# A change to a kernel

A Trainium2 kernel in raw Bass. Each change is traced through the code before it is run; then its result is given, and at the end why.

## The inputs

From the reference program:

~~~python
kernel_name = 'mk_decoder_postln_d2_seqx_r8_8e0897'
~~~

The reference program's inputs, by name, type and shape:

~~~text
x: float32 [4, 256, 256]
ctx_512: float32 [4, 512, 64]
L0_attn_Wq: float32 [256, 256]
L0_attn_Wk: float32 [256, 256]
L0_attn_Wv: float32 [256, 256]
L0_attn_Wo: float32 [256, 256]
L0_xattn_Wq: float32 [2048, 256]
L0_xattn_w_kc_q: float32 [16, 128, 192]
L0_xattn_w_kc_kv: float32 [16, 128, 64]
L0_xattn_W_qr: float32 [16, 192, 64]
L0_xattn_W_kr: float32 [16, 64, 64]
L0_xattn_Wo: float32 [256, 2048]
L0_ffn_gate_w: float32 [8, 256]
L0_ffn_w13: float32 [8, 512, 256]
L0_ffn_w2: float32 [8, 256, 256]
L0_ffn_sw1: float32 [256, 256]
L0_ffn_sw2: float32 [256, 256]
L0_ffn_sw3: float32 [256, 256]
L0_ffn_expert_bias: float32 [8]
L1_attn_w_qkv: float32 [768, 256]
L1_attn_q_norm_w: float32 [256]
L1_attn_k_norm_w: float32 [256]
L1_attn_w_o: float32 [256, 256]
L1_xattn_Wq: float32 [2048, 256]
L1_xattn_w_kc_q: float32 [16, 128, 192]
L1_xattn_w_kc_kv: float32 [16, 128, 64]
L1_xattn_W_qr: float32 [16, 192, 64]
L1_xattn_W_kr: float32 [16, 64, 64]
L1_xattn_Wo: float32 [256, 2048]
L1_ffn_gate_w: float32 [32, 256]
L1_ffn_Wg: float32 [32, 256, 96]
L1_ffn_Wu: float32 [32, 256, 96]
L1_ffn_Wd: float32 [32, 96, 256]
L1_ffn_cWg: float32 [16, 256, 128]
L1_ffn_cWu: float32 [16, 256, 128]
L1_ffn_cWd: float32 [16, 128, 256]
~~~

## The kernel

This version passes the check below. Parts that the changes do not touch are left out, as marked.

~~~python
from contextlib import ExitStack
import numpy as np
import concourse.bass as bass
from concourse import mybir
F32 = mybir.dt.float32
F32R = mybir.dt.float32r
BF16 = mybir.dt.bfloat16
I32 = mybir.dt.int32
U32 = mybir.dt.uint32
ALU = mybir.AluOpType
ACT = mybir.ActivationFunctionType
AX = mybir.AxisListType
P = 128
B, S, D = 4, 256, 256
NT = B * S // P
DC = D // P
# ... lines 17 to 21 left out
E0, HID = 8, 256
# ... lines 23 to 35 left out
def program(nc, a, out):
    ctx = ExitStack()
    with ctx:
        rounded_buffers = {}
        def rat(kb, n):
            if (kb, n) not in rounded_buffers:
                with nc.sbuf_tensor(f"below_rounded{len(rounded_buffers)}", [P, int(kb * 256)], F32), \
                        nc.sbuf_tensor(f"rounded_at_{int(kb * 1024)}_{n}", [P, n], F32R) as t:
                    rounded_buffers[kb, n] = t[:, :]
            return rounded_buffers[kb, n]
        with nc.sbuf_tensor("mem", [P, 53120], F32) as mem:
            pass
        pp = [ctx.enter_context(nc.psum_tensor(f"ps{i}", [P, 1024], F32)) for i in range(4)]
        ps = [pp[i // 2][:, i % 2 * 512:(i % 2 + 1) * 512] for i in range(8)]
        def sem(name):
            return ctx.enter_context(nc.semaphore(name))
        def at(kb, n, dt=F32, pattern=None, **k):
            words = n if dt != BF16 else n // 2
            v = mem[:, int(kb * 256):int(kb * 256) + words]
            v = v if dt == F32 else v.bitcast(dt)
            return v.rearrange(pattern, **k) if pattern else v
# ... lines 57 to 63 left out
        KH, KL = ([rat(kb + 2 * b, L) for b in range(B)] for kb in (32, 192))
        QS = [rat(40 + 2 * h, B * S // 2) for h in range(H)]
        PW = at(72, NPAIR * D, pattern="p (g n) -> p g n", g=NPAIR)
        PR = [at(kb, L) for kb in (80, 82, 84, 86, 200, 202)]
        SB = [[1, 2, 7], [0, 1, 2, 7]]
        CT = [at(kb, NPAIR * B * S, pattern="p (g s) -> p g s", g=NPAIR) for kb in (136, 136)]
# ... lines 70 to 105 left out
        q_a, q_c, q_d = sem("q_exponents"), sem("q_rounded"), sem("q_clipped")
# ... lines 107 to 109 left out
        f_up, f_silu, f_sh = sem("f_shared_psum"), sem("f_shared_silu"), sem("f_shared_ready")
        f_mr, f_mr_ev, f_qt, f_qt_ev = sem("f_mask_psum"), sem("f_mask_ready"), sem("f_tokT_psum"), sem("f_tokT_ready")
        f_qm, f_h, f_hs, f_hh = sem("f_masked_ready"), sem("f_hidden_psum"), sem("f_hidden_silu"), sem("f_hidden_ready")
# ... lines 113 to 151 left out
        T1a = at(88, H * DK, pattern="p (h d) -> p h d", h=H)
        T1b = at(92, H * DK, pattern="p (h d) -> p h d", h=H)
        T2 = at(96, H * DK, pattern="p (h d) -> p h d", h=H)
        T2T = at(80, NPAIR * K, pattern="p (g k) -> p g k", g=NPAIR)
        NWT = at(56, NPAIR * D, pattern="p (g n) -> p g n", g=NPAIR)
        kvraw = at(192, B * KC * DK, pattern="p (n d) -> p n d", d=DK)
        kvtmp = at(196, B * KC * DK, pattern="p (n d) -> p n d", d=DK)
        kvtab = at(188, 2 * KC * DK, pattern="p (a k d) -> p a k d", a=2, k=KC)
        FOLDS0, FOLDS1 = 20, 28
        NW8, EARLY8 = 24, 8
        raww = [at(176, 512), at(178, 512), col(512)]
        expw = [at(172, 512), at(174, 512)]
        rndw = [at(188 + i, 512, BF16) for i in range(4)]
        late8 = [at(kb, 512, BF16) for kb in [120 + i for i in range(16)]]
        rawa, expa, rnda = [at(152, 512), at(154, 512)], [at(156, 512), at(158, 512)], [at(82, 512, BF16), at(83, 512, BF16)]
        w13T = at(104, DC * E0 * 2 * HID, BF16, "p (c n) -> p c n", c=DC)
        w2T = at(120, 2 * E0 * D, BF16, "p (c n) -> p c n", c=2)
        mrow = at(40, 2 * E0 * B * S, BF16, "p (m s) -> p m s", m=2 * E0)
        q8 = at(72, 2 * NT * D, BF16, "p (s t d) -> p s t d", s=4, t=4)
        qT8 = at(94, 2 * DC * B * S, BF16, "p (s c t) -> p s c t", s=4, c=DC)
        shT = at(86, 2 * B * S, pattern="p (m s) -> p m s", m=2)
        QM = [at(160 + 16 * i, E0 * DC * 512, BF16, "p (e c s) -> p e c s", e=E0, c=DC) for i in range(2)]
        HM = [at(kb, E0 * DC * 512, BF16, "p (e c s) -> p e c s", e=E0, c=DC) for kb in (136, 160, 176, 104)]
        sw2T = at(192, 2 * D, pattern="p (c n) -> p c n", c=2)
# ... lines 176 to 181 stand in the diff
        blkP = [col(16) for _ in range(2)]
        limita = [col(3 * 16).rearrange("p (v b) -> p v b", v=3) for _ in range(2)]
        limitw = [ps[0][:, 48 * i:48 * i + 48].rearrange("p (v b) -> p v b", v=3) for i in range(2)]
        limit_of = col(3)
        score0, choice0 = (col(NT * E0).rearrange("p (t e) -> p t e", e=E0) for _ in range(2))
        max0 = col(NT * 8).rearrange("p (t e) -> p t e", e=8)
        idx0 = col(NT * 8).bitcast(U32).rearrange("p (t e) -> p t e", e=8)
        pick0 = col(NT * 4).rearrange("p (t k) -> p t k", k=4)
        hot0 = col(2 * NT * E0).rearrange("p (j t e) -> p j t e", j=2, t=NT)
        hot0b = col(NT * E0).bitcast(BF16).rearrange("p (j t e) -> p j t e", j=2, t=NT)
        prod0 = col(2 * NT * E0).rearrange("p (j t e) -> p j t e", j=2, t=NT)
        top0 = col(2 * NT).rearrange("p (j t) -> p j t", j=2)
        den0 = col(NT)
        wqkv = at(128, DC * 3 * D, pattern="p (c n) -> p c n", c=DC)
        wo1 = [at(kb, 2 * D, pattern="p (c n) -> p c n", c=2) for kb in (134, 202)]
        nw1 = at(198, 2 * D, pattern="p (a n) -> p a n", a=2)
        rope1 = at(201.5, 2 * 2 * HD1, pattern="p (a q d) -> p a q d", a=2, q=2)
        mask1, maskb = at(200, 3 * P), at(162, 3 * P, BF16)
        QK1 = [at(144 + 4 * i, 2 * NH1 * 32, pattern="p (h d) -> p h d", d=32) for i in range(2)]
        qS, kS = ([at(kb + 4 * b, 4 * S, pattern="p (c s) -> p c s", c=4) for b in range(B)] for kb in (40, 56))
        V1 = [at(104 + 2 * t, 2 * D, pattern="p (h v d) -> p h v d", h=NH1, v=2) for t in range(NT)]
        V1pad = at(104, NT * 2 * D, pattern="p (h v d) -> p h v d", v=2, d=HD1)[:, :, 1, :]
        junk, rb = at(138, 512), at(136, 512)
        qh, ra = [at(kb, 512) for kb in (120, 122)], at(124, 512)
        pr1 = [at(120 + 2 * i, 512) for i in range(6)]
        PT1 = [at(kb, 512) for kb in (132, 136, 138, 140)]
# ... lines 208 to 237 left out
        iota_tile, before_e, of_expert = cst[0:E1, 336:400], cst[0:E1, 400:432], cst[0:E1, 432:436]
        region = cst[:, 436:468]
        ones = at(206.75, P)
        onesb = at(207.25, P, BF16)
        rows1 = at(24, 8 * ROW, pattern="p (i d) -> p i d", i=8)
        xT1 = at(33, 2 * D, pattern="p (i c s) -> p i c s", i=2, c=DC)
        sg1, ab1 = (at(kb, 2 * 256, pattern="p (i n) -> p i n", i=2) for kb in (35, 37))
        aT2 = at(39, 2 * 256, pattern="p (i v s) -> p i v s", i=2, v=2)
        y1 = at(41, 4 * D, pattern="p (i d) -> p i d", i=4)
        where = at(45, 3 * 64).bitcast(I32).rearrange("p (k i) -> p k i", k=3)
        of_tile = at(46, 64)
        hit, wt1 = at(46.5, 16, pattern="p (i k) -> p i k", i=4), at(46.75, 4)
        lg1, score1, rw1, rank1 = (at(kb, NT * E1, pattern="p (t e) -> p t e", e=E1) for kb in (47, 48, 49, 60))
        hot1, prod1 = (at(kb, NT * K1 * E1, pattern="p (t j e) -> p t j e", j=K1, e=E1) for kb in (50, 54))
        mask4 = at(58, NT * E1, BF16, "p (t e) -> p t e", e=E1)
        max1 = at(58.5, NT * 8, pattern="p (t e) -> p t e", e=8)
        idx1 = at(58.75, NT * 8).bitcast(U32).rearrange("p (t e) -> p t e", e=8)
        red1, den1 = at(59, NT), at(59.25, NT)
        posf = at(59.5, NT * K1, pattern="p (t j) -> p t j", j=K1)
        pos = at(59.75, NT * K1).bitcast(I32).rearrange("p (t j) -> p t j", j=K1)
        counts, tiles_of, start_of, end_of, shift_of = (at(61 + 0.125 * i, 1) for i in range(5))
        from_start, from_end, inside = (at(62 + 0.25 * i, 64) for i in range(3))
        table = at(63, 4 * 64, pattern="p (k i) -> p k i", k=4)
# ... lines 261 to 266 stand in the diff
                return copy(T1a[:, k::2, :], src[:, :].rearrange("p (h d) -> p h d", d=DK))
            if k < 4:
                return copy(T1b[0:64, k - 2::2, :], src[0:64, :].rearrange("p (h d) -> p h d", d=DK))
            if k < 6:
                return copy(T2T[:, 4 * (k - 4):4 * (k - 4) + 4, :], src[:, :].rearrange("p (g k) -> p g k", k=K))
            if k < 8:
                return copy(T2[:, 8 * (k - 6):8 * (k - 6) + 8, :], src[:, :].rearrange("p (h d) -> p h d", d=DK))
            if k < 12:
                return copy(NWT[:, 2 * (k - 8):2 * (k - 8) + 2, :], src[:, :].rearrange("p (g n) -> p g n", g=2))
            if k < 16:
                return copy(NW[:, :, (k - 12) * D:(k - 11) * D].rearrange("p c (g n) -> p g c n", g=2),
                            src[:, :].rearrange("p (g c n) -> p g c n", g=2, c=DC))
            return copy(PW[:, 2 * (k - 16):2 * (k - 16) + 2, :], src[:, :].rearrange("p (g n) -> p g n", g=2))
        @block.sync
        def _(sp):
            def blocks_of(v):
                return v.rearrange("(k p) d -> p k d", p=P)
            load(sp, "xT", XT, a["xT"])
            load(sp, "a0qk", wqk, a["a0_wqk"])
            load(sp, "a0v", wv0, a["a0_wv"])
            load(sp, "x", XW, a["x"])
            load(sp, "ident", ident, a["ident"])
# ... lines 289 to 300 left out
            for k in range(NW8):
                if k >= 3:
                    sp.wait_ge(q_c, k - 2)
# ... lines 304 to 306 left out
                if k == EARLY8:
                    sp.wait_ge(ld["route"], 80)
                    sp.dma_start(blocks_of(sums[0])[:, NT:NT + 1, :], empty_row[:, 0:D].unsqueeze(1)).then_inc(s_fill, 16)
                    sp.dma_start(blocks_of(sums[1]), empty_row[:, 0:D].unsqueeze(1).to_broadcast([P, NT + 1, D])).then_inc(s_fill, 16)
                sp.dma_start(raww[k % 3], a["f0_w"][:, k, :]).then_inc(raw_ld[k % 3], 16)
                if k >= EARLY8:
                    b0, b1 = 17 * (k - EARLY8), min(17 * (k - EARLY8) + 17, DUMMY + 1)
                    sp.dma_start(blocks_of(slots)[:, b0:b1, :], empty_row.unsqueeze(1).to_broadcast([P, b1 - b0, ROW])).then_inc(s_fill, 16)
# ... lines 315 to 319 left out
            sp.wait_ge(f_wt_ev, NW8 // 2)
            sp.wait_ge(f_wt, NW8 // 2)
            sp.wait_ge(f_up, 4)
# ... lines 323 to 368 left out
        def _(pe):
# ... lines 370 to 616 left out
            def experts_layer0():
                pe.wait_ge(xT_ready, 2 * NT)
                pe.wait_ge(q_d, NW8)
                for f in range(EARLY8 // 2, NW8 // 2):
                    weights_turned(f, ps[4 + f % 2], late8[2 * f - EARLY8:2 * f - EARLY8 + 2], f - 1)
                pe.wait_ge(f_hot, 1)
                for f in range(4 * E0):
                    j, e, h = f // (2 * E0), f // 2 % E0, f % 2
                    if f < 2:
                        pe.wait_ge(f_wt_ev, NW8 // 2)
                    if f >= 2:
                        pe.wait_ge(f_mr_ev, f - 1)
                    for t in range(4):
                        hot = hot0b[:, j, 4 * h + t, e:e + 1].to_broadcast([P, P])
                        mm = pe.matmul(ps[4 + f % 2][:, t * P:(t + 1) * P], hot, identb, start=True, stop=True)
                    mm.then_inc(f_mr, 1)
                def token_transposes(s):
                    pe.wait_ge(q_d, NW8 + 2 * s + 2)
                    if s >= 2:
                        pe.wait_ge(f_qt_ev, s - 1)
                    dst = ps[6 + s % 2][:, :].bitcast(BF16).rearrange("p (c t) -> p c t", c=DC)
                    for t in range(4):
                        for c in range(DC):
                            mm = pe.transpose(dst[:, c, t * P:(t + 1) * P], q8[:, s, t, c * P:(c + 1) * P], identb)
# ... lines 641 to 657 stand in the diff
                        pe.wait_ge(f_qt_ev, 4)
                    if s >= 2:
                        pe.wait_ge(f_ht_ev, s - 1)
                    dst = ps[6 + s % 2][:, :].bitcast(BF16).rearrange("p (c t) -> p c t", c=DC)
                    for t in range(4):
                        for c in range(2):
# ... lines 664 to 685 stand in the diff
            def experts_layer0_out(t, bank):
                pe.wait_ge(f_hm, 2 * (t // 4) + 2)
                if t == 0:
                    pe.wait_ge(f_sh, 4)
                for c in range(2):
                    pe.matmul(bank, shT[:, c, t * P:(t + 1) * P], sw2T[:, c, :], start=c == 0, stop=False)
                for j in range(2):
                    for e in range(E0):
                        for c in range(2):
                            mm = pe.matmul(bank, HM[2 * (t // 4) + j][:, e, c, (t % 4) * P:(t % 4 + 1) * P],
                                           w2T[:, c, e * D:(e + 1) * D], start=False, stop=j == c == 1 and e == E0 - 1)
                return mm
            def window_attention():
                pe.wait_ge(ld["a1w"], 48)
                def transposes(t):
                    pe.wait_ge(a1_qp, t + 1)
                    if t >= 2:
                        pe.wait_ge(a1_tev, t - 1)
                        pe.wait_ge(a1_tev_d, t - 1)
                    for a2 in range(2):
                        for c in range(4):
                            mm = pe.transpose(ps[4 + 2 * (t % 2) + a2][:, c * P:(c + 1) * P],
                                              QK1[t % 2][:, 16 * a2 + 4 * c:16 * a2 + 4 * c + 4, :].rearrange("p h d -> p (h d)"), ident)
# ... lines 709 to 729 left out
                for m in range(PAIRS1 + 3):
                    if m < PAIRS1:
# ... lines 732 to 740 left out
                        for hh in [0] * (KEEP_FIRST if m < 3 else KEEP) + [0, 1]:
                            pe.matmul(ps[2 * (m % 2) + hh], identb, mask.unsqueeze(1).to_broadcast([P, g, 512 // g]), start=True, stop=False,
# ... lines 743 to 933 left out
            output_and_layernorm(1, cross_attention_out(0), (lambda t: ps[0][:, t * E0:(t + 1) * E0], gate0, f_log, NT))
# ... lines 935 to 948 left out
        def _(dve):
            def step(ins):
                link(dve, dve_step, "dve", ins)
            def output_and_layernorm(n):
                def normalise(t):
                    g = NT * n + t
                    dve.wait_ge(rstd_ready, g + 1)
                    dve.tensor_scalar(X[:, t, :], X[:, t, :], aggr[:, t, 0:1], rstd[:, t:t + 1],
                                      ALU.subtract, ALU.mult).then_inc(xn_ready, 1)
                for t in range(NT):
# ... lines 959 to 969 left out
                    if n == 0 and t % 2 == 0:
                        exponents(4 + t // 2, raww[(4 + t // 2) % 3])
# ... lines 972 to 974 left out
            def channel_attention():
# ... lines 976 to 978 left out
                def neg_max(b):
# ... lines 980 to 982 left out
                    dve.tensor_scalar(a0nm[:, b, :], a0nm[:, b, :], SC0, None, ALU.mult).then_inc(a0_max, 1)
# ... lines 984 to 986 left out
                for b in range(B):
                    dve.wait_ge(a0_exp, b + 1)
                    step(dve.reciprocal(a0rec[:, b, :], a0sum[:, b, :]))
                    for m in range(DC):
                        last = dve.tensor_scalar(A0[b % 2][:, m, :], A0[b % 2][:, m, :], a0rec[:, b, m:m + 1], None, ALU.mult)
# ... lines 992 to 1010 left out
            def cross_attention(lay, first, end):
                u0, g0 = UNITS * lay, UNITS // 4 * lay
                for i in range(first, end + 4):
# ... lines 1014 to 1032 left out
                    if lay == 0:
                        k, part = EARLY8 + i // 5, i % 5
                        if k < NW8 and part < 3:
                            exponents(k, raww[k % 3], part)
                        if EARLY8 < k <= NW8 and part >= 3:
# ... lines 1038 to 1040 left out
            def exponents(k, src, part=None):
                pw = blkP[k % 2]
                ex, limits = (expw[k % 2], limitw[k % 2]) if k < NW8 else (expa[k % 2], limita[k % 2])
                if part in (None, 0):
                    if k < NW8:
                        dve.wait_ge(raw_ld[k % 3], 16 * (k // 3 + 1))
                    if k >= 2:
                        dve.wait_ge(q_c, k - 1)
                    step(dve.tensor_scalar(ex.bitcast(I32), src.bitcast(I32), 0x7F800000, None, ALU.bitwise_and))
                if part in (None, 1):
                    step(dve.tensor_reduce(pw, by_block(ex), AX.X, ALU.max))
                    step(dve.tensor_tensor(limits, pw.unsqueeze(1).to_broadcast([P, 3, 16]),
                                           limit_of.unsqueeze(2).to_broadcast([P, 3, 16]), ALU.mult))
                if part in (None, 2):
                    dve.scalar_tensor_tensor(by_block(ex), by_block(ex), 1.5 * 2.0 ** 20, per_block(limits[:, 2, :]),
                                             ALU.mult, ALU.max).then_inc(q_a, 1)
            def per_block(v):
                return v.unsqueeze(2).to_broadcast([P, 16, BLK])
            def clipped(k, r, dst, part=None):
                limits = limitw[k % 2] if k < NW8 else limita[k % 2]
                if part in (None, 0):
                    dve.wait_ge(q_c, k + 1)
# ... lines 1063 to 1065 left out
            def experts_layer0():
                dve.wait_ge(ld["route"], 80)
                dve.wait_ge(f_sig, 1)
                bias = bias0.unsqueeze(1).to_broadcast([P, NT, E0])
                step(dve.tensor_tensor(choice0, score0, bias, ALU.add))
                for t in range(NT):
                    last = dve.max(max0[:, t, :], choice0[:, t, :])
                step(last)
                for t in range(NT):
                    last = dve.max_index(idx0[:, t, :], max0[:, t, :], choice0[:, t, :])
                step(last)
                step(dve.tensor_copy(pick0[:, :, 0:2], idx0[:, :, 0:2]))
                for j in range(2):
                    last = dve.tensor_tensor(hot0[:, j, :, :], iota[:, 0:E0].unsqueeze(1).to_broadcast([P, NT, E0]),
                                             pick0[:, :, j:j + 1].to_broadcast([P, NT, E0]), ALU.is_equal)
                step(last)
                dve.tensor_copy(hot0b.rearrange("p j t e -> p (j t e)"), hot0.rearrange("p j t e -> p (j t e)")).then_inc(f_hot, 1)
                for j in range(2):
                    last = dve.tensor_tensor(prod0[:, j, :, :], hot0[:, j, :, :], score0, ALU.mult)
                step(last)
                step(dve.tensor_reduce(top0, prod0, AX.X, ALU.add))
                step(dve.tensor_tensor(den0, top0[:, 0, :], top0[:, 1, :], ALU.add))
                step(dve.tensor_scalar(den0, den0, 1e-20, None, ALU.add))
                step(dve.reciprocal(den0, den0))
                step(dve.tensor_tensor(top0, top0, den0.unsqueeze(1).to_broadcast([P, 2, NT]), ALU.mult))
# ... lines 1091 to 1122 stand in the diff
                        s = n // 2
                        j, t0 = s % 2, 4 * (s // 2) + 2 * (n % 2)
                        if n >= 2:
                            dve.wait_ge(q_c, k - 1)
                        for t in range(2):
                            last = dve.tensor_scalar(rawa[k % 2][:, t * D:(t + 1) * D], X[:, t0 + t, :],
                                                     top0[:, j, t0 + t:t0 + t + 1], None, ALU.mult)
                        step(last)
# ... lines 1131 to 1162 stand in the diff
                        hidden_masked(1)
                for s in range(2, 4):
                    hidden_masked(s)
            def window_attention():
                dve.wait_ge(ld["a1n"], 16)
                dve.wait_ge(ld["a1tab"], 32)
                dve.tensor_copy(maskb, mask1).then_inc(a1_mb, 1)
                hf = HD1 // 2
                def turned(t):
                    dve.wait_ge(a1_tp, t + 1)
                    dve.tensor_copy(kS[t // 2][:, :, (t % 2) * P:(t % 2 + 1) * P],
                                    ps[5 + 2 * (t % 2)].rearrange("p (c s) -> p c s", c=4)).then_inc(a1_tev_d, 1)
                for t in range(NT + 2):
                    if t < NT:
                        dve.wait_ge(a1_rs, t + 1)
                        for a2 in range(2):
                            last = dve.scalar_tensor_tensor(qh[t % 2][:, a2 * D:(a2 + 1) * D], ps[2 * (t % 2)][:, a2 * D:(a2 + 1) * D],
                                                            rs1[:, t, a2:a2 + 1], nw1[:, a2, :], ALU.mult, ALU.mult)
                        last.then_inc(a1_qh, 1)
                        dve.wait_ge(a1_qh, t + 1)
                        src = qh[t % 2].rearrange("p (h d) -> p h d", d=HD1)
                        rot = rb.rearrange("p (h d) -> p h d", d=HD1)
                        for lo, hi in ((0, hf), (hf, 0)):
                            last = dve.tensor_tensor(rot[:, :, lo:lo + hf], src[:, :, hi:hi + hf],
                                                     rope1[:, 1, t % 2:t % 2 + 1, lo:lo + hf].to_broadcast([P, 32, hf]), ALU.mult)
                        step(dve.tensor_tensor(ra.rearrange("p (h d) -> p h d", d=HD1), src,
                                               rope1[:, 0, t % 2:t % 2 + 1, :].to_broadcast([P, 32, HD1]), ALU.mult))
# ... lines 1190 to 1195 left out
                    if t >= 2:
                        turned(t - 2)
# ... lines 1198 to 1238 left out
            def rotated_queries(half):
# ... lines 1240 to 1242 left out
                for k in range(half * NPAIR, (half + 1) * NPAIR):
                    if k >= 2:
                        dve.wait_ge(x_q2, k - 1)
                    for ch in range(3):
# ... lines 1247 to 1249 left out
                        for v in range(2):
                            if ch != 1:
                                last = dve.tensor_tensor(QR[k % 2][:, ch, v, :].rearrange("p (b s) -> p b s", b=2),
                                                         bank[:, :].rearrange("p (b s) -> p b s", b=2),
                                                         qtab[:, v, ch, :].unsqueeze(1).to_broadcast([P, 2, S]), ALU.mult)
                                continue
                            for hh in range(2):
                                r = slice(64 * hh, 64 * hh + 64)
                                last = dve.tensor_tensor(QR[k % 2][64 * v:64 * v + 64, 1, hh, :].rearrange("p (b s) -> p b s", b=2),
                                                         bank[r, :].rearrange("p (b s) -> p b s", b=2),
                                                         qtab[r, v, 1, :].unsqueeze(1).to_broadcast([64, 2, S]), ALU.mult)
# ... lines 1261 to 1264 left out
            def route_layer1(b):
                two = slice(2 * b, 2 * b + 2)
                wide = [P, 2, K1, E1]
# ... lines 1268 to 1270 left out
                dve.tensor_tensor(lg1[:, two, :], lg, red1[:, two].unsqueeze(2).to_broadcast([P, 2, E1]), ALU.subtract).then_inc(e_cent, 1)
# ... lines 1272 to 1279 left out
                step(dve.tensor_tensor(hot1[:, two, :, :], iota.unsqueeze(1).unsqueeze(1).to_broadcast(wide),
                                       XW[:, two, EX:EX + K1].unsqueeze(3).to_broadcast(wide), ALU.is_equal))
# ... lines 1282 to 1285 left out
                step(dve.tensor_tensor(prod1[:, two, :, :], hot1[:, two, :, :], rw1[:, two, :].unsqueeze(2).to_broadcast(wide), ALU.mult))
# ... lines 1287 to 1289 left out
                step(dve.tensor_tensor(XW[:, two, WT:WT + K1], XW[:, two, WT:WT + K1],
                                       den1[:, two].unsqueeze(2).to_broadcast([P, 2, K1]), ALU.mult))
                dve.wait_ge(e_rank, b + 1)
                step(dve.tensor_tensor(rank1[:, two, :], ps[RB[b]][:, 64:128].rearrange("p (t e) -> p t e", e=E1),
                                       region.unsqueeze(1).to_broadcast([P, 2, E1]), ALU.add))
                step(dve.tensor_tensor(prod1[:, two, :, :], hot1[:, two, :, :], rank1[:, two, :].unsqueeze(2).to_broadcast(wide), ALU.mult))
                step(dve.tensor_reduce(posf[:, two, :], prod1[:, two, :, :], AX.X, ALU.add))
                dve.tensor_copy(pos[:, two, :], posf[:, two, :]).then_inc(e_pos, 1)
            def tables_layer1():
# ... lines 1299 to 1310 left out
                for k in range(3):
                    dve.tensor_scalar(table[r, k, :], inside[r, :], of_expert[:, k:k + 1], None, ALU.mult)
                dve.scalar_tensor_tensor(table[r, 3, :], iota_tile, shift_of[r, :], inside[r, :], ALU.add, ALU.mult).then_inc(e_rhs, 1)
                dve.wait_ge(e_tab, 1)
                dve.tensor_copy(of_tile, ps[3][:, 128:192])
                dve.tensor_scalar(where[:, 0:2, :], ps[3][:, 0:128].rearrange("p (k i) -> p k i", k=2), 1.0, float(CHUNK_KB[0] * 256),
                                  ALU.mult, ALU.add)
                dve.tensor_scalar(where[:, 2, :], ps[3][:, 192:256], float(P), float(DUMMY * P), ALU.mult, ALU.add).then_inc(e_tabs, 1)
            def experts_layer1():
                dve.wait_ge(e_tabs, 1)
                def weight_of(i):
                    dve.wait_ge(row_ld[i % 4], 16 * (i // 4 + 1))
                    row = rows1[:, i % 8, :]
                    step(dve.scalar_tensor_tensor(hit[:, i % 4, :], row[:, EX:EX + K1], of_tile[:, i:i + 1], row[:, WT:WT + K1],
                                                  ALU.is_equal, ALU.mult))
                    dve.tensor_reduce(wt1[:, i % 4:i % 4 + 1], hit[:, i % 4, :], AX.X, ALU.add).then_inc(e_w, 1)
                def acts(i):
# ... lines 1328 to 1331 left out
                    dve.tensor_tensor(ab1[:, i % 2, 0:I1], both[:, 0:I1], sg1[:, i % 2, 0:I1], ALU.mult)
                    dve.scalar_tensor_tensor(ab1[:, i % 2, I1:I1 + IC1], both[:, I1:I1 + IC1], 0.05, sg1[:, i % 2, I1:I1 + IC1],
                                             ALU.mult, ALU.mult).then_inc(e_a, 1)
# ... lines 1335 to 1340 left out
                def weighted(i):
# ... lines 1342 to 1345 left out
                    dve.tensor_scalar(y1[:, i % 4, :], ps[6 + i % 2][:, 0:D], wt1[:, i % 4:i % 4 + 1], None, ALU.mult).then_inc(e_y, 1)
# ... lines 1347 to 1354 left out
                def normalise(t):
                    dve.wait_ge(rstd_ready, 5 * NT + t + 1)
                    dve.tensor_scalar(X[:, t, :], X[:, t, :], aggr[:, t, 0:1], rstd[:, t:t + 1],
                                      ALU.subtract, ALU.mult).then_inc(xn_ready, 1)
# ... lines 1359 to 1373 left out
            for k in range(4):
                exponents(k, raww[k % 3])
# ... lines 1376 to 1396 left out
        def _(act):
# ... lines 1398 to 1464 left out
                                       ps[3 + j % 2][:, :].rearrange("p (k s) -> p k s", k=KC), ACT.Copy)\
                           .then_inc(x_tev_a, 1)
                    if i < end:
                        act.wait_ge(x_max, u0 + i + 1)
                        if i >= 6:
                            act.wait_ge(x_t, u0 + i - 5)
                        act.activation(PR[i % 6], ps[SB[lay][i % len(SB[lay])]][:, :], ACT.Exp, bias=nmax[:, i % 8:i % 8 + 1],
                                       accum_out=esum[:, i % 8:i % 8 + 1]).then_inc(x_exp, 1)
            def weights_copied(f, bank):
                act.wait_ge(f_wt, f + 1)
                dst = w13T[:, :, f * 512:(f + 1) * 512] if f < 8 else w2T[:, :, (f - 8) * 512:(f - 7) * 512]
                act.activation(dst, bank[:, :].bitcast(BF16).rearrange("p (c n) -> p c n", c=DC), ACT.Copy).then_inc(f_wt_ev, 1)
            def experts_layer0():
                act.wait_ge(f_log, 1)
                act.activation(score0.rearrange("p t e -> p (t e)"), ps[0][:, 0:NT * E0], ACT.Sigmoid).then_inc(f_sig, 1)
                for f in range(EARLY8 // 2, NW8 // 2):
                    weights_copied(f, ps[4 + f % 2])
                for f in range(4 * E0):
                    act.wait_ge(f_mr, f + 1)
                    act.activation(mrow[:, f // 2, (f % 2) * 512:(f % 2 + 1) * 512], ps[4 + f % 2][:, :], ACT.Copy)\
                       .then_inc(f_mr_ev, 1)
                def turned(s, done, bank, ev):
# ... lines 1487 to 1514 stand in the diff
            def window_attention():
                for t in range(NT + 2):
                    if t < NT:
                        act.wait_ge(a1_qkv, t + 1)
                        for a2 in range(2):
                            last = act.activation(junk[:, a2 * D:(a2 + 1) * D], ps[2 * (t % 2)][:, a2 * D:(a2 + 1) * D], ACT.Square,
                                                  accum_out=ss1[:, t, a2:a2 + 1])
                        last.then_inc(a1_sq, 1)
                        act.activation(V1[t][:, :, 0, :], ps[2 * (t % 2) + 1][:, 0:D].rearrange("p (h d) -> p h d", d=HD1), ACT.Copy)\
                           .then_inc(a1_vh, 1)
                        act.wait_ge(a1_sq, t + 1)
                    j = t - 2
                    if j >= 0:
                        act.wait_ge(a1_tp, j + 1)
                        act.activation(qS[j // 2][:, :, (j % 2) * P:(j % 2 + 1) * P],
                                       ps[4 + 2 * (j % 2)].rearrange("p (c s) -> p c s", c=4), ACT.Copy).then_inc(a1_tev, 1)
                for m in range(PAIRS1 + 2):
                    j = m - 2
                    if 0 <= j < PAIRS1:
                        for hh in range(2):
                            if window_copy[j, hh][0] == "act":
                                act.wait_ge(a1_t, 2 * j + hh + 1)
# ... lines 1537 to 1555 left out
            def experts_layer1():
# ... lines 1557 to 1569 left out
                for n in range(TILES):
# ... lines 1571 to 1575 left out
                    act.activation(sg1[:, n % 2, 0:I1 + IC1], ps[2 + n % 2][:, 0:I1 + IC1], ACT.Silu).then_inc(e_silu, 1)
# ... lines 1577 to 1593 left out
        def _(pool):
            def step(ins):
                link(pool, pool_step, "pool", ins)
            def output_and_layernorm(n):
                for t in range(NT):
                    rstd_of(NT * n + t, t)
                    if n == 0 and t % 2 == 0:
                        k = 4 + t // 2
                        rounded(k, raww[k % 3], expw[k % 2], rndw[k % 4])
            def rstd_of(g, t):
                pool.wait_ge(var_ready, g + 1)
                step(pool.tensor_scalar(vareps[:, t:t + 1], aggr[:, t, 1:2], 1.0, LN_EPS, ALU.mult, ALU.add))
                pool.tensor_tensor(rstd[:, t:t + 1], vareps[:, t:t + 1], mhalf, ALU.pow).then_inc(rstd_ready, 1)
            def rotate_context():
# ... lines 1608 to 1610 left out
                def table(i, d0, d1):
                    return kvtab[:, i:i + 1, :, d0:d1].to_broadcast([P, B, KC, d1 - d0])
                hf = DK // 2
                pool.tensor_tensor(by_batch(KV[:, :, 0, :], 0, DK), by_batch(kvraw, 0, DK), table(0, 0, DK), ALU.mult)
                pool.tensor_tensor(by_batch(kvtmp, 0, hf), by_batch(kvraw, hf, DK), table(1, 0, hf), ALU.mult)
                step(pool.tensor_tensor(by_batch(kvtmp, hf, DK), by_batch(kvraw, 0, hf), table(1, hf, DK), ALU.mult))
                pool.tensor_tensor(KV[:, :, 1, :], KV[:, :, 0, :], kvtmp, ALU.add).then_inc(kv_rot, 1)
                pool.wait_ge(kv_rot, 1)
                pool.tensor_copy(KV[:, :, 0, :], KV[:, :, 1, :]).then_inc(kv_rot, 1)
            def cross_attention(lay):
                u0 = UNITS * lay
                for i in range(UNITS):
                    pool.wait_ge(x_rec, u0 + i + 1)
                    pool.tensor_scalar(PR[i % 6], PR[i % 6], rinv[:, i % 8:i % 8 + 1], 1.0, ALU.mult, ALU.mult)\
                        .then_inc(x_nrm, 1)
                    k, part = EARLY8 + i // 5, i % 5
                    if lay == 0 and k < NW8 and part >= 3:
                        rounded(k, raww[k % 3], expw[k % 2], rndw[k % 4], part - 3)
            def rounded(k, src, ex, r, part=None):
                if part in (None, 0):
                    pool.wait_ge(q_a, k + 1)
                    step(pool.tensor_tensor(src, ex, src, ALU.add))
                if part in (None, 1):
                    if 4 <= k < EARLY8 + 4:
                        pool.wait_ge(f_wt, min((k - 4) // 2 + 1, EARLY8 // 2))
                    elif k >= 2:
                        pool.wait_ge(q_d, k - 1)
                    pool.tensor_tensor(r, src, ex, ALU.subtract).then_inc(q_c, 1)
                    pool.wait_ge(q_c, k + 1)
# ... lines 1640 to 1646 stand in the diff
                    last = pool.memset(QK1[i][:, :, HD1:32], 0.0)
                last.then_inc(a1_pad, 1)
                for t in range(NT):
                    pool.wait_ge(a1_sq, t + 1)
                    pool.tensor_scalar(sse1[:, t, 0:1], ss1[:, t, 0:1], HD1 / D, RMS_EPS * HD1, ALU.mult, ALU.add)
                    step(pool.tensor_scalar(sse1[:, t, 1:2], ss1[:, t, 1:2], 1.0 / D, RMS_EPS, ALU.mult, ALU.add))
                    pool.tensor_tensor(rs1[:, t, :], sse1[:, t, :], mhalf2, ALU.pow).then_inc(a1_rs, 1)
                pool.memset(V1pad, 0.0).then_inc(a1_vpad, 1)
                for m in range(PAIRS1):
                    g = window_pair(m)[3]
                    pool.wait_ge(a1_rc, m + 1)
                    for hh in range(2):
                        v = pr1[(2 * m + hh) % 6].rearrange("p (g w) -> p g w", g=g)
                        pool.tensor_tensor(v, v, rc1[m % 4][:, g * hh:g * hh + g].unsqueeze(2).to_broadcast([P, g, 512 // g]), ALU.mult)\
                            .then_inc(a1_nm, 1)
            def experts_layer1():
                pool.wait_ge(s_fill, 16 * (NW8 - EARLY8 + 2))
                for t in range(NT):
                    pool.wait_ge(e_pos, t // 2 + 1)
                    for j in range(K1):
                        pool.indirect_dma_start(slots, bass.IndirectOffsetOnAxis(ap=pos[:, t, j:j + 1].bitcast(U32), axis=0),
                                                XW[:, t, :], None, bounds_check=DUMMY * P - 1, oob_is_err=True).then_inc(s_scat, 16)
# ... lines 1669 to 1683 left out
            for k in range(4):
                rounded(k, raww[k % 3], expw[k % 2], rndw[k % 4])
# ... lines 1686 to 1696 left out
def layouts(i):
# ... lines 1698 to 1764 left out
    turned = np.concatenate([s[hf:], -s[:hf]])
    o["x1_tab"] = np.ascontiguousarray(np.stack([np.tile(c.T, (2, 1)), np.tile(turned, (2, 1))])
# ... lines 1767 to 1805 left out
~~~

## The check

Each version is built for the chip and then run in the instruction-level simulator with its race detector on. The run must end, and the outputs must be finite and agree with the reference within bounds. A version can fail by a data race, a semaphore race, a deadlock, NaN or inf, wrong values, a read of memory that it has not written, or a refusal by the build. The simulator fills memory that was never written with NaN and refuses most reads of bytes that still belong to an earlier tile.

## Change 1, to the kernel above

~~~diff
--- before.py
+++ after.py
@@ -176,6 +176,8 @@
         sw1T = at(200, DC * HID, pattern="p (c n) -> p c n", c=DC)
         sw3T = at(202, DC * HID, pattern="p (c n) -> p c n", c=DC)
         sg0 = [at(194, 512), at(196, 512)]
+        first_hidden = [at(80, 512), at(84, 512)]
+        SHARED = [0, 2, 4, 4]
         sh0 = [at(194 + i, D) for i in range(4)]
         gate0, gate1 = col(DC * E0).rearrange("p (c e) -> p c e", c=DC), col(DC * E1).rearrange("p (c e) -> p c e", c=DC)
         iota, bias0 = col(E1), col(E0)
@@ -261,6 +263,8 @@
         R = [at(kb, NT * D, pattern="p (t d) -> p t d", t=NT) for kb in (48, 56)]
         RB = [6, 7, 0, 1]
         block = ctx.enter_context(nc.Block())
+        def hidden_at(k):
+            return first_hidden[k % 2] if k < NW8 + 10 else rawa[k % 2]
         def folded(k, copy):
             src = ps[6 + k % 2]
             if k < 2:
@@ -641,17 +645,21 @@
                     mm.then_inc(f_qt, 1)
                 pe.wait_ge(ld["sw"], 48)
                 pe.wait_ge(f_sig, 1)
-                for k in range(4):
-                    if k % 2 == 0:
-                        token_transposes(k // 2)
+                def shared(k):
                     m, h = k // 2, k % 2
-                    if k >= 2:
-                        pe.wait_ge(f_sh, k - 1)
+                    if k == 3:
+                        pe.wait_ge(f_sh, 3)
                     for w, o in ((sw1T, 0), (sw3T, 1)):
                         for c in range(DC):
-                            mm = pe.matmul(ps[2 * (k % 2) + o][:, :], w[:, c, m * P:(m + 1) * P],
+                            mm = pe.matmul(ps[SHARED[k] + o][:, :], w[:, c, m * P:(m + 1) * P],
                                            XT[:, c, h * 512:(h + 1) * 512], start=c == 0, stop=c == DC - 1)
                     mm.then_inc(f_up, 1)
+                token_transposes(0)
+                shared(0)
+                shared(1)
+                pe.wait_ge(f_mr_ev, 4 * E0)
+                shared(2)
+                token_transposes(1)
                 def hidden_transposes(s):
                     pe.wait_ge(q_d, NW8 + 8 + 2 * s + 2)
                     if s == 0:
@@ -664,22 +672,24 @@
                             mm = pe.transpose(dst[:, c, t * P:(t + 1) * P], q8[:, s, t, c * P:(c + 1) * P], identb)
                     mm.then_inc(f_ht, 1)
                 for s in range(4):
-                    if s == 0:
-                        token_transposes(2)
-                        token_transposes(3)
-                    pe.wait_ge(f_qm, s + 1)
                     for t in range(4):
                         w = 4 * s + t
                         if w == 0:
-                            pe.wait_ge(f_sh, 4)
+                            pe.wait_ge(f_sh, 2)
                         if w >= 4:
                             pe.wait_ge(f_hh, w - 3)
                         for e in range(E0):
+                            if t == 0 and e % 4 == 0:
+                                pe.wait_ge(f_qm, 2 * s + 1 + e // 4)
                             for c in range(DC):
                                 mm = pe.matmul(ps[w % 4][:, :], QM[s % 2][:, e, c, t * P:(t + 1) * P],
                                                w13T[:, c, e * 512:(e + 1) * 512], start=e == c == 0,
                                                stop=e == E0 - 1 and c == DC - 1)
                         mm.then_inc(f_h, 1)
+                    if s == 0:
+                        shared(3)
+                    if s < 2:
+                        token_transposes(s + 2)
                     if s >= 1:
                         hidden_transposes(s - 1)
                 hidden_transposes(3)
@@ -1091,32 +1101,38 @@
                 def shared(k):
                     m, h = k // 2, k % 2
                     dve.wait_ge(f_silu, k + 1)
-                    dve.tensor_tensor(shT[:, m, h * 512:(h + 1) * 512], ps[2 * (k % 2) + 1][:, :], sg0[k % 2], ALU.mult)\
+                    dve.tensor_tensor(shT[:, m, h * 512:(h + 1) * 512], ps[SHARED[k] + 1][:, :], sg0[k % 2], ALU.mult)\
                        .then_inc(f_sh, 1)
                 def piece(n):
                     return q8[:, n // 2, 2 * (n % 2):2 * (n % 2) + 2, :].rearrange("p t d -> p (t d)")
+                def masked_four(dst, s, e):
+                    j, h = s % 2, s // 2
+                    wide = [P, 4, DC, 512]
+                    return dve.tensor_tensor(dst[:, e:e + 4, :, :], qT8[:, s, :, :].unsqueeze(1).to_broadcast(wide),
+                                             mrow[:, j * E0 + e:j * E0 + e + 4, h * 512:(h + 1) * 512].unsqueeze(2).to_broadcast(wide),
+                                             ALU.mult)
                 def masked(s):
-                    j, h = s % 2, s // 2
                     dve.wait_ge(f_qt_ev, s + 1)
                     if s == 0:
                         dve.wait_ge(f_mr_ev, 4 * E0)
                     if s >= 2:
                         dve.wait_ge(f_h, 4 * (s - 1))
-                    for e in range(E0):
-                        for c in range(DC):
-                            last = dve.tensor_tensor(QM[s % 2][:, e, c, :], qT8[:, s, c, :],
-                                                     mrow[:, j * E0 + e, h * 512:(h + 1) * 512], ALU.mult)
-                    last.then_inc(f_qm, 1)
+                    for e in range(0, E0, 4):
+                        masked_four(QM[s % 2], s, e).then_inc(f_qm, 1)
                 def hidden_masked(s):
-                    j, h = s % 2, s // 2
                     dve.wait_ge(f_ht_ev, s + 1)
                     if s:
                         dve.wait_ge(f_h, 16 if s >= 2 else 12)
-                    for e in range(E0):
-                        for c in range(DC):
-                            last = dve.tensor_tensor(HM[s][:, e, c, :], qT8[:, s, c, :],
-                                                     mrow[:, j * E0 + e, h * 512:(h + 1) * 512], ALU.mult)
+                    for e in range(0, E0, 4):
+                        last = masked_four(HM[s], s, e)
                     last.then_inc(f_hm, 1)
+                def hidden(w):
+                    k = NW8 + 8 + w // 2
+                    dve.wait_ge(f_hs, w + 1)
+                    if w % 2 == 0 and w >= 4:
+                        dve.wait_ge(q_c, k - 1)
+                    dve.tensor_tensor(hidden_at(k)[:, (w % 2) * D:(w % 2 + 1) * D], ps[w % 4][:, D:2 * D], sh0[w % 4],
+                                      ALU.mult).then_inc(f_hh, 1)
                 for n in range(9):
                     k = NW8 + n
                     if n < 8:
@@ -1131,32 +1147,35 @@
                         exponents(k, rawa[k % 2])
                     if n >= 1:
                         clipped(k - 1, rnda[(k - 1) % 2], piece(n - 1))
-                    if n == 5:
-                        masked(0)
-                    if n == 6:
+                    if n == 3:
                         shared(0)
                         shared(1)
-                    if n == 8:
+                        masked(0)
+                    if n == 4:
                         shared(2)
+                    if n == 5:
+                        masked(1)
+                    if n == 6:
+                        hidden(0)
+                        hidden(1)
+                    if n == 7:
                         shared(3)
-                        masked(1)
-                dve.wait_ge(f_qt, 4)
+                        hidden(2)
+                        hidden(3)
+                masked(2)
                 for w in range(16):
                     k = NW8 + 8 + w // 2
-                    dve.wait_ge(f_hs, w + 1)
-                    if w % 2 == 0:
-                        dve.wait_ge(q_c, k - 1)
-                    dve.tensor_tensor(rawa[k % 2][:, (w % 2) * D:(w % 2 + 1) * D], ps[w % 4][:, D:2 * D], sh0[w % 4],
-                                      ALU.mult).then_inc(f_hh, 1)
+                    if w >= 4:
+                        hidden(w)
                     if w % 2 == 1:
                         dve.wait_ge(f_hh, w + 1)
-                        exponents(k, rawa[k % 2])
+                        exponents(k, hidden_at(k))
                     if w % 2 == 1 and w >= 3:
                         clipped(k - 1, rnda[(k - 1) % 2], piece(w // 2 - 1))
                     if w == 15:
                         clipped(k, rnda[k % 2], piece(7))
-                    if w in (4, 8):
-                        masked(w // 4 + 1)
+                    if w == 7:
+                        masked(3)
                     if w == 10:
                         hidden_masked(0)
                     if w == 14:
@@ -1487,28 +1506,28 @@
                     act.wait_ge(done, s + 1)
                     act.activation(qT8[:, s, :, :], ps[bank + s % 2][:, :].bitcast(BF16).rearrange("p (c t) -> p c t", c=DC),
                                    ACT.Copy).then_inc(ev, 1)
-                for k in range(4):
-                    if k % 2:
-                        act.wait_ge(f_up, k + 1)
+                def shared(k):
+                    act.wait_ge(f_up, k + 1)
                     if k >= 2:
                         act.wait_ge(f_sh, k - 1)
-                    if k % 2 == 0:
-                        turned(k // 2, f_qt, 6, f_qt_ev)
-                        act.wait_ge(f_up, k + 1)
-                    act.activation(sg0[k % 2], ps[2 * (k % 2)][:, :], ACT.Silu).then_inc(f_silu, 1)
+                    act.activation(sg0[k % 2], ps[SHARED[k]][:, :], ACT.Silu).then_inc(f_silu, 1)
+                turned(0, f_qt, 6, f_qt_ev)
+                shared(0)
+                shared(1)
+                shared(2)
+                turned(1, f_qt, 6, f_qt_ev)
                 for w in range(16):
-                    if w == 0:
-                        turned(2, f_qt, 6, f_qt_ev)
-                        turned(3, f_qt, 6, f_qt_ev)
                     act.wait_ge(f_h, w + 1)
-                    if w == 0:
-                        act.wait_ge(f_sh, 4)
                     if w >= 4:
                         act.wait_ge(f_hh, w - 3)
                     act.activation(sh0[w % 4], ps[w % 4][:, 0:D], ACT.Silu).then_inc(f_hs, 1)
+                    if w == 3:
+                        shared(3)
+                    if w in (3, 7):
+                        turned(2 + w // 4, f_qt, 6, f_qt_ev)
                     if w >= 8 and w % 4 == 0:
                         s = w // 4 - 2
-                        act.wait_ge(f_qm, s + 1)
+                        act.wait_ge(f_qm, 2 * s + 2)
                         turned(s, f_ht, 6, f_ht_ev)
                 for s in (2, 3):
                     turned(s, f_ht, 6, f_ht_ev)
@@ -1640,7 +1659,7 @@
             def experts_layer0():
                 for n in range(16):
                     k = NW8 + n
-                    rounded(k, rawa[k % 2], expa[k % 2], rnda[k % 2])
+                    rounded(k, hidden_at(k) if n >= 8 else rawa[k % 2], expa[k % 2], rnda[k % 2])
             def window_attention():
                 pool.wait_ge(o_ready, 3 * NT)
                 for i in range(2):
~~~

### Trace

1. The hunks in order:
   - Names: `first_hidden` at 80 KiB and 84 KiB (2 KiB each); `SHARED = [0, 2, 4, 4]` gives the PSUM bank pair per shared step.
   - `hidden_at(k)`: `first_hidden` for k < 34, else `rawa`.
   - PE: `shared(k)` becomes a function, with order tokens 0, shared 0, 1, a wait `f_mr_ev` 32, shared 2, tokens 1. In the loop over s, `f_qm` is waited per half, shared(3) follows s=0, and tokens 2 and 3 follow s=0 and s=1.
   - DVE: `masked_four` with 4-D operands, `f_qm` twice per s, `hidden(w)`, and a new interleave.
   - ACT: a new order for `shared` and `turned`.
   - Pool: `rounded` takes `hidden_at(k)` for n >= 8.

2. Space of `first_hidden`: it covers 80–82 and 84–86 KiB. `rnda` is 82–84, `shT` is 86–90, and `q8` is 72 plus 2·8·256 words. `at` with BF16 halves n = 4096 to 2048 words, 8 KiB, so `q8` is 72–80. `qT8` is 94 plus 2·2·1024 = 4096 bf16, 8 KiB, so 94–102. `w13T` is 104–120. Among the printed buffers, the older owners of 80–86 are PR (80, 82, 84 among them) and `T2T`. PR's layer-0 reads by PE precede `experts_layer0`: DVE's `f_sig` wait follows `f_log`, which follows PE's output projection. No overlap remains among live printed buffers.

3. PSUM banks for the shared steps: k=0 uses 0 and 1, k=1 uses 2 and 3, k=2 and k=3 use 4 and 5. Banks 4 and 5 are the mask banks `ps[4 + f % 2]`; PE waits `f_mr_ev` 32 before shared(2), so ACT has copied all masks. Bank 0 also held the logits and `limitw`; PE waits `f_sig` 1 before shared(0), and `limitw` served k < 24, complete under `q_d` NW8, the last use being `clipped`. For k=3, PE waits `f_sh` 3, so DVE's read of bank 5 and, through `f_silu`, ACT's read of bank 4 are finished. Closed.

4. The expert matmuls w = 0..3 use banks 0..3. w=0 waits `f_sh` 2, which covers shared 0 and 1 on banks 0–3. For w >= 4, `f_hh` w−3 covers ACT's and DVE's reads of bank w%4. Closed. `experts_layer0_out` waits `f_sh` 4 before reading `shT`.

5. Banks 6 and 7: tokens s use 6 + s%2, and tokens 2 waits `f_qt_ev` 1. `hidden_transposes(0)` writes bank 6 after `f_qt_ev` 4; `hidden_transposes(1)` writes bank 7, also after 4. `f_ht_ev` s−1 serves s >= 2. PE order is w0–3, shared(3), tokens 2; w4–7, tokens 3, hidden 0; w8–11, hidden 1; w12–15, hidden 2; hidden 3.

6. Deadlock run, first part. DVE n=0..2: pieces with `exponents(24..26)` and `clipped(24, 25)`. `q_d` counts clips. At n=2, `clipped(25)` gives q_d = 26, which is NW8+2, the value tokens 0 needs. PE then runs tokens 0 and shared 0, 1. ACT runs the masks, turned 0, shared 0 (`f_up` 1), shared 1, shared 2 (`f_up` 3, `f_sh` 1).
   DVE n=3: `clipped(26)`, then shared 0 and shared 1, then masked(0), which waits `f_qt_ev` 1 and `f_mr_ev` 32. None of these needs later DVE work. n=4: `clipped(27)` makes q_d = 28, then shared(2) waits `f_silu` 3; PE's shared(2) needs only `f_mr_ev`, and ACT's sg0[0] needs `f_sh` 1. PE tokens 1 needs q_d 28, met. n=5: `clipped(28)`, masked(1) waits `f_qt_ev` 2; ACT's turned 1 follows shared 2. Met.

7. Second part. PE s=0 waits `f_sh` 2, `f_qm` 1 and 2, then w0–3. ACT w0..3 make `f_hs` 4. DVE n=6: hidden(0), hidden(1). n=7: shared(3) waits `f_silu` 4; ACT runs shared(3) after w=3, needing `f_up` 4 and `f_sh` 2. PE's shared(3) needs `f_sh` 3, given at n=4. w1..w3 need no `f_hh`. Then hidden(2), hidden(3). n=8: `clipped(31)`, q_d = 32. PE tokens 2 needs q_d 30: `clipped(29)` falls in n=6, before hidden(0). Met. Then masked(2) needs `f_qt_ev` 3 and `f_h` 4. ACT's turned(2) follows shared(3) at w=3. Met.

8. Third part. Does PE s=1 need DVE work that waits on it? w=4..7 need `f_qm` 4 (n=5) and `f_hh` 1..4 (n=6, 7). DVE's hidden(4) waits `f_hs` 5, from ACT w=4: `f_h` 5. Tokens 3 needs q_d 32 and `f_qt_ev` 2. hidden_transposes(0) needs q_d 34 and `f_qt_ev` 4; ACT's turned(3) comes after w=7, which needs `f_h` 8 and `f_hh` 4. Clips of 32 and 33: in the loop w=3 clips k−1 = 32, and w=5 clips 33, giving q_d 34. s=2 w=8..11 needs `f_qm` 5 and 6 from masked(2), `f_hh` 5..8. DVE w=7: hidden(7), `exponents(35)`, `clipped(34)`, masked(3) waiting `f_qt_ev` 4 and `f_h` 8. ACT w=7 then turned(3). Met.
   ACT w=8: `f_h` 9, `f_hh` 5, then `f_qm` 2 and turned(0, f_ht). That writes `qT8[:, 0]`, last read by masked(0): `f_qm` 2 means both halves done. At w=12, s=1, `f_qm` 4. Closed. Afterwards turned 2 and 3 on `f_ht` overwrite `qT8[:, 2..3]`; masked(3) precedes `f_hh` 9 on DVE, and ACT's w=12 waits `f_hh` 9.

9. DVE w=10: hidden_masked(0) waits `f_ht_ev` 1, from ACT after w=8. PE's hidden_transposes(0) precedes w8. `HM[0]` is 136–152, over no QM slot. hidden_masked(1) writes `HM[1]` 160–176, QM[0], after `f_h` 12. At w=14 it needs `f_ht_ev` 2, from ACT w=12, after PE hidden 1 with q_d 36: w=9 clips 35. Met. PE hidden 2 needs q_d 38: w=13 clips 37. Met.

10. Buffer reuse in `hidden(w)`: w=0..3 write `first_hidden` for k = 32, 33 with no `q_c` wait. Are these bytes fresh? Pool has not touched them as sources before k=32. For w=4, k=34, the destination is `rawa[0]`, last used by k=32 before and now by k=30. The wait `q_c` 33 means Pool's k=32 is done, which covers k=30. For w=6, k=35, `rawa[1]`, last k=31, wait `q_c` 34. Closed. `expa` is gated inside `exponents` by `q_c` k−1, and `rnda` in `rounded` by `q_d`.
   `exponents(k)` at w=1 reads `hidden_at(32)` after `f_hh` 2. Pool reads the same buffer under `q_a`. `clipped(k)` reads `rnda`, `limita[k%2]`: `exponents(k)` for the next parity uses the other limit, and k+1 precedes clipped(k). Order is unchanged at n=8: `exponents(32)` is not issued at n=8, only `clipped(31)`. At w=1 `exponents(32)` follows it.

11. Are 4-D operands legal on VectorE, and do shapes agree? `dst[:, e:e+4, :, :]` is [128, 4, 2, 512], contiguous, so it merges. `qT8[:, s]` unsqueezed is [128, 4, 2, 512] with steps 0, 512, 1; since qT8's c dimension has step B·S/2 = 512 (2·DC·B·S/2 over s=4, c=2 gives t=512), c and t could merge. `mrow` slices [128, 4, 512] at step 1024, unsqueezed with step 0 over c: 4, 2, 512 with steps 1024, 0, 1. That is three free dimensions plus the partition.

12. Is that within the instruction's form? The Trainium skill names `s3s3d3_tt` as three 3-D patterns for the two-tensor layout. Does 3-D count the partition? Its SBUF page says an operand is a start address with step/num pairs in the 4-D layout and the partition count apart. Passing code settles it: route_layer1 issues `prod1[:, two, :, :]` times `rank1[...].unsqueeze(2).to_broadcast(wide)`, wide = [P, 2, K1, E1], with steps over t, 0, and e, and `prod1` slices likewise. That is three free dimensions with a zero middle step, in the same instruction with the same ALU op. Leading zero steps also appear in `limit` tensors. So the form holds. dtypes are BF16 throughout; the products by 0 or 1 are exact.

13. Race on `f_qm`: PE waits 2s+1+e//4; only DVE increments it, in order. For s=0 t=0, e=0 needs 1, e=4 needs 2. masked(2) overwrites QM[0] after `f_h` 4. Later t need no wait. `sg0` at 194–198 and `sh0` at 194–198 KiB share bytes: `sh0[i]` is 194+i, `sg0[0]` 194–196, `sg0[1]` 196–198.

14. Is that sharing ordered? The old ACT code waited `f_sh` 4 at w == 0, and the old PE waited `f_sh` 4 before the first expert matmul. Both are gone. ACT w=0 and w=1 write `sh0[0]` and `sh0[1]`, the bytes of `sg0[0]`, which DVE's shared(2) reads. ACT w=0 waits only `f_h` 1. That needs PE's `f_sh` 2, `f_qm` 2 (masked(0), n=3) and q_d 28 (`clipped(27)`, n=4, issued before shared(2)). No chain reaches the increment `f_sh` 3. PE asks for `f_sh` 3 only in shared(3), after w=3. So ACT's write and DVE's read are unordered.

15. A second consequence of the same sharing: ACT's w=2 and w=3 write 196–198 KiB, then ACT's shared(3) writes `sg0[1]` over them. DVE at n=7 waits `f_silu` 4 in shared(3) and only then reads `sh0[2]` and `sh0[3]` in hidden(2) and hidden(3). It reads shared-expert silu values. DVE's read is ordered after ACT's shared(3), and gives wrong hidden values.

16. Weighing: no deadlock was found and the operand forms hold. Two faults come from `sg0` and `sh0` sharing 194–198 KiB. The overwrite is certain and gives wrong values. The unordered write of `sh0[0]` against the read of `sg0[0]` comes earlier and is what a race detector reports during the run, even if timing happens to keep the accesses apart. The forecast is a data race, with wrong values behind it.

Verdict before the run: it fails with a data race (chance of passing: 4 in 100).

### Result

The version failed with a data race.

~~~text
RaceCondition: Single-core race (core 0)
WRITE(mem) without proper synchronization with prior op READ(mem) which is DVE instruction #606, but this WRITE is only synchronized with DVE instructions through #605.
Prior Instruction I-12938 : DVE TensorTensor wait:S[f_shared_silu]>=3 out=[dt.float32@mem_set+23040:[[53120, 128], [1, 512]]] in=[dt.float32@ps2_set+512:[[1024, 128], [1, 512]], dt.float32@mem_set+49664:[[53120, 128], [1, 512]]] op=AluOpType.mult  update:S[f_shared_ready]++1
Current Instruction I-17103 : ACT Activation wait:S[f_hidden_psum]>=1 out=[dt.float32@mem_set+49664:[[53120, 128], [1, 256]]] in=[dt.float32@ps0_set:[[1024, 128], [1, 256]], 0, 1, 0] func=ActivationFunctionType.Silu  update:S[f_hidden_silu]++1
~~~

## Trying a fix

Step 14 found it: word 49664 is 194 KiB, read as `sg0[0]` by DVE #606 (`f_shared_silu` 3, shared(2)) and overwritten by ACT's `sh0[0]` at `f_hidden_psum` 1. Separate bytes for `sg0` also cure step 15; 136–140 KiB wait unused for `HM[0]`.

~~~diff
--- before.py
+++ after.py
@@ -176,5 +176,5 @@
         sw1T = at(200, DC * HID, pattern="p (c n) -> p c n", c=DC)
         sw3T = at(202, DC * HID, pattern="p (c n) -> p c n", c=DC)
-        sg0 = [at(194, 512), at(196, 512)]
+        sg0 = [at(136, 512), at(138, 512)]
         first_hidden = [at(80, 512), at(84, 512)]
         SHARED = [0, 2, 4, 4]
~~~

`sg0` and `sh0` no longer meet, so the interleaved order stands. ACT's `f_log` wait follows PE's last reads of `CT[0]`, which held 136–140 KiB. DVE reads `sg0` for the last time at n=7, and its `f_hh` waits in the loop order those reads before `hidden_masked(0)` writes `HM[0]` at w=10. The remaining risks are a left-out user of these bytes or of `first_hidden`, and a fault the race hid. Passing is likely. Chance of passing: 84 in 100.

The patched version passed the check.

The pass confirms `sg0` at 136–140 KiB; the patched version was not run on a chip. The patch cures the fault: it separates the bytes, adds no wait and gives up nothing of the change. Step 15's overwrite goes with it, though no run tested that alone. That these bytes are idle before `HM[0]`, and that `f_log` follows PE's last reads of `CT[0]`, rests partly on left-out lines.

## Why change 1 failed

The deciding rule comes from the code and the message: a write needs a semaphore path from an earlier read of the same bytes by another engine. Before the change, ACT's wait for `f_sh` 4 at w = 0 supplied it, and PE's wait for `f_sh` 4 ahead of the first expert matmul did too.

The hazard would stand on a chip too: the Trainium skill's architecture page says engines synchronize only through semaphores and calls unsynchronized access to the same memory a real hazard.

The trace in hindsight. Step 14 decided it, and its pair is the pair reported. Step 2 is false on one extent: `shT` holds 2·B·S = 2048 float32 words, 8 KiB, so it is 86–94 KiB, not 86–90; the conclusion that nothing printed overlaps `first_hidden` still holds. Two slips change nothing: in step 11 the count that gives t = 512 is 2·DC·B·S over 8, without the further division by 2, and in step 12 the quoted instruction multiplies `hot1` by `rank1` into `prod1`. Steps 6 and 10 rest partly on left-out lines of `clipped`, where `q_d` is likely raised.

Step 15's second fault follows from the code, but it was never seen in a run: the first run stopped at the race, and the patched version separates those bytes as well.

To carry over. When a change interleaves two phases that used to be separated by a wait, list the scratch buffers of both phases in bytes and check whether any shared bytes relied on the removed wait.
